# A change to a kernel

A Trainium2 kernel in raw Bass. Each change is traced through the code before it is run; then its result is given, and at the end why.

## The inputs

From the reference program:

~~~python
kernel_name = 'mk_adaln_ffn_d4_seqx_r8_fb1cd3'
~~~

The reference program's inputs, by name, type and shape:

~~~text
x: float32 [4, 256, 256]
fside_BxSxS_0: float32 [4, 256, 256]
cond_512: float32 [4, 64]
L0_cond_w: float32 [256]
L0_cond_u: float32 [256]
L0_ffn_w_gate: float32 [1024, 256]
L0_ffn_w_up: float32 [1024, 256]
L0_ffn_w_down: float32 [256, 1024]
L1_cond_w: float32 [256]
L1_cond_u: float32 [256]
L1_ffn_rw1: float32 [256, 128]
L1_ffn_rw2: float32 [128, 8]
L1_ffn_w1: float32 [8, 256, 1024]
L1_ffn_b1: float32 [8, 1024]
L1_ffn_w2: float32 [8, 1024, 256]
L1_ffn_b2: float32 [8, 256]
L2_cond_w: float32 [256]
L2_cond_u: float32 [256]
L2_ffn_wq_gate: int32 [704, 256]
L2_ffn_s_gate: float32 [704]
L2_ffn_wq_up: int32 [704, 256]
L2_ffn_s_up: float32 [704]
L2_ffn_wq_down: int32 [256, 704]
L2_ffn_s_down: float32 [256]
L3_cond_w: float32 [256]
L3_cond_u: float32 [256]
L3_ffn_ln_w: float32 [256]
L3_ffn_ln_b: float32 [256]
L3_ffn_W1: float32 [1024, 256]
L3_ffn_b1: float32 [1024]
L3_ffn_W2: float32 [256, 1024]
L3_ffn_b2: float32 [256]
~~~

## The kernel

This version passes the check below. Parts that the changes do not touch are left out, as marked.

~~~python
from contextlib import ExitStack
import concourse.bass as bass
from concourse import mybir
P = 128
ALU = mybir.AluOpType
ACT = mybir.ActivationFunctionType
F32 = mybir.dt.float32
BF16 = mybir.dt.bfloat16
I32 = mybir.dt.int32
U32 = mybir.dt.uint32
AX = mybir.AxisListType
MAGIC = 1.5 * 2.0 ** 23
def bass_adaln_ffn_stack(nc: bass.Bass, A, out: bass.AP):
    B, S, C = A["x_bsc"].shape[0], 256, 256
    NT = B * S
    T = NT // P
    KC = C // P
    L = 4
    H0 = 1024
    HC0 = H0 // P
    E = A["moe_w1"].shape[0]
    HI = A["moe_w1"].shape[2]
    IC = HI // P
    HC2 = A["q_gateT"].shape[1] // P
# ... lines 25 to 29 left out
    TILES = (2 * NT + E) // P + E
    with ExitStack() as ctx:
# ... lines 32 to 37 left out
        ek = sb("ek", [P, KC, NT])
        ekv = sb("ekv", [P, KC, NT])
        g = sb("g", [P, 2, KC, NT])
        y1 = sb("y1", [P, T, C])
        nf = sb("nf", [P, NT])
        nb = sb("nb", [P, NT])
        df = sb("df", [P, NT])
        db = sb("db", [P, NT])
        gv = sb("gv", [P, NT])
        decay = sb("decay", [P, NT + 1])
        template = sb("template", [P, NT + 1])
        ratio = sb("ratio", [P, 2, KC, NT])
        yT = sb("yT", [P, KC, NT])
        big = sb("big", [P, 16384])
        small = sb("small", [P, 1200])
        wu = sb("wu", [P, 2, L, KC])
        ew = sb("ew", [P, L, KC])
        cond = sb("cond", [P, B, A["cond"].shape[1]])
        tf = sb("tf", [P, 4, B])
        identf = sb("identf", [P, P])
        identb = sb("identb", [P, P], BF16)
        onesf = sb("onesf", [P, P])
        magic = sb("magic", [P, 2])
        w3T = sb("w3T", [P, 2, KC * H3], BF16)
        ps = [ctx.enter_context(nc.psum_tensor(f"bank{i}", [P, 512], F32)) for i in range(8)]
        wgu = big[:, 0:4096].rearrange("p (m k h) -> p m k h", m=2, k=KC)
        wd = big[:, 4096:6144].rearrange("p (c n) -> p c n", c=HC0)
        wgu_t = big[:, 6144:8192].bitcast(BF16).rearrange("p (m k h) -> p m k h", m=2, k=KC)
# ... lines 66 to 73 stand in the diff
        hT = yT[:].rearrange("p k t -> p (k t)")[:, 0:HI].rearrange("p (c t) -> p c t", c=IC)
        h1 = yT[:].rearrange("p k t -> p (k t)")[:, HI:2 * HI]
        gcT = big[0:2 * E, RING * EW:RING * EW + NT]
        yr = [y1[:], yT[:].rearrange("p k (a c) -> p (k a) c", c=C)]
        qgu = big[:, 0:2 * KC * HQ].rearrange("p (m k h) -> p m k h", m=2, k=KC)
        qd = big[:, 3072:3072 + HC2 * C].rearrange("p (c n) -> p c n", c=HC2)
        h2T = big[:, 4608:4608 + HC2 * NT].rearrange("p (c t) -> p c t", c=HC2)
        silu2 = big[:, 10752:11776].rearrange("p (b n) -> p b n", b=2)
        sdrow = big[:, 11776:12032]
        lnw = big[:, 12032:12288]
        lnb = big[:, 12288:12544]
        b1row = big[0:1, 12544:13568]
        b2row = big[0:1, 13568:13824]
        y3 = big[:, 0:2048].rearrange("p (t c) -> p t c", t=T)
        xh = big[:, 2048:4096].rearrange("p (t c) -> p t c", t=T)
        res = big[:, 4096:5120].bitcast(BF16).rearrange("p (t c) -> p t c", t=T)
# ... lines 90 to 101 left out
        ss = small[:, 0:8]
        amax = small[:, 8:16]
        r_ = small[:, 16:24]
        ax = small[:, 24:32]
        kq = small[:, 32:40]
        fx = small[:, 40:56].rearrange("p (m t) -> p m t", m=2)
        wsum = small[:, 56:59]
        wmean = small[:, 59:62]
        wscale = small[:, 62:65]
# ... lines 111 to 152 left out
        pexp = small[:, 1184:1192]
        hrT = db
        NAMES = """zeroed zero_fill ld_v ld_small ld_w ld_w3 ld_cb r1_tr y1_ready y1_tr cum_ready pos_ready
# ... lines 156 to 162 stand in the diff
            gate_ready gcT_tr gcT_ready ps1_ready ps2_ready x_l1 bias_ready l1_done clamped2 w3amax w3exp
            w3q w3t w3_copy l2_int xt2_tr sig2 y2T_ready gu2_ready silu2_ready h2_ready down2 x_l2 scaled2
            r3_tr r3_copy sig3 y3_ready var3 pow3 ln3 hq3 hq3_tr hq3T u3_ready a3_ready g3_ready q3_ready
# ... lines 166 to 173 left out
        def copy_q3T(act, sc, i):
# ... lines 175 to 177 left out
            sc.activation(q3T[:, i % 2], ps[4 + i % 2][:].bitcast(BF16).rearrange("p (c t) -> p c t", c=HC3),
                          ACT.Copy).then_inc(s["q3T_ready"], 1)
        def copy_yo(dve, ve, j):
            dve.wait_ge(s["ps2_ready"], j + 1)
# ... lines 182 to 184 left out
        def add_down(dve, ve, i):
            dve.wait_ge(s["down_ready"], i + 1)
            ve.scalar_tensor_tensor(x[:, i], ps[2 + i % 2][:, 0:C], fx[:, 1, i:i + 1], x[:, i],
                                    ALU.mult, ALU.add).then_inc(s["x_l0"], 1)
# ... lines 189 to 194 left out
        def transpose_w3(pe, te):
            pe.wait_ge(s["w3q"], 2)
            for b in range(4):
                bank = ps[b][:].bitcast(BF16)
                for j in range(8):
                    if b < 2:
                        src = w3q[:, 0, j * C + b * P:j * C + (b + 1) * P]
                    else:
                        c, k = 4 * (b - 2) + j // 2, j % 2
                        src = w3q[:, 1, k * H3 + c * P:k * H3 + (c + 1) * P]
                    ins = te.transpose(bank[:, j * P:(j + 1) * P], src, identb[:])
                ins.then_inc(s["w3t"], 1)
        def down3(pe, te, i):
# ... lines 208 to 218 left out
            te.matmul(ps[6 + i % 2][:, 0:C], onesf[0:1, :], b2row, start=False, stop=True).then_inc(s["d3_ready"], 1)
        @block.sync
        def _(sp):
            sp.dma_start(v[:], A["kT"].rearrange("(k p) t -> p k t", p=P)).then_inc(s["ld_v"], 16)
            sp.dma_start(cond[:], A["cond"].unsqueeze(0).to_broadcast([P, B, A["cond"].shape[1]])).then_inc(s["ld_small"], 16)
            sp.dma_start(wu[:], A["wu_cols"]).then_inc(s["ld_small"], 16)
            sp.dma_start(sgu, A["s_gu"]).then_inc(s["ld_small"], 16)
            sp.dma_start(yT[:], A["xT"].rearrange("(k p) t -> p k t", p=P)).then_inc(s["ld_xt"], 16)
# ... lines 227 to 234 left out
            sp.dma_start(XG.rearrange("(n p) c -> p n c", p=P),
                         zeros[:].unsqueeze(1).to_broadcast([P, TILES, C])).then_inc(s["zero_fill"], 16)
            sp.wait_ge(s["x_l0"], T)
            for e in range(E):
                if e == RING:
                    sp.wait_ge(s["table_ready"], 1)
                if e >= RING:
                    last = sp.value_load(table[0:1, 2 * TILES + e - RING:2 * TILES + e - RING + 1], min_val=1, max_val=TILES)
                    sp.wait_ge(s["ps2_ready"], last)
# ... lines 244 to 248 left out
                sp.dma_start(big[:, at + B1_AT:at + EW], A["moe_b1"][e:e + 1].to_broadcast([P, HI])).then_inc(s["ld_w"], 16)
                sp.wait_ge(s["ld_w"], 48 * (e + 1))
            sp.wait_ge(s["ratio_ready"], 2 * L)
# ... lines 252 to 255 left out
            sp.wait_ge(s["ps2_ready"], TILES)
# ... lines 257 to 269 left out
        def _(pool):
            gp = nc.gpsimd
            steps = [0]
            def link(ins):
                steps[0] += 1
                ins.then_inc(s["pool_step"], 1)
                pool.wait_ge(s["pool_step"], steps[0])
# ... lines 277 to 282 left out
            gp.memset(magic[:, 1:2], -MAGIC)
# ... lines 284 to 286 left out
            link(gp.iota(table[:, 0:TILES], pattern=[[1, TILES]], base=0, channel_multiplier=0))
            gp.tensor_copy(iota_t[:], table[:, 0:TILES])
            gp.affine_select(out=tri[:], in_=tri[:], compare_op=ALU.is_gt, fill=0.0, base=0,
                             pattern=[[1, P]], channel_multiplier=-1)
            gp.memset(reset.rearrange("p (e t) -> p e t", t=T)[:, :, 0:1], 0.0).then_inc(s["iota_done"], 1)
# ... lines 292 to 300 stand in the diff
                pool.wait_ge(s["euk_ready"], n + 1)
                if n >= 1:
                    pool.wait_ge(s["gv_used"], n)
                link(gp.tensor_tensor(g[:, l, k], g[:, l, k], ek[:, k], ALU.subtract))
                gp.tensor_tensor(gv[:], g[:, l, k], v[:, k], ALU.mult).then_inc(s["gv_ready"], 1)
            def power(i, src_sem, n, dst, src, dst_sem):
                pool.wait_ge(src_sem, n)
                gp.tensor_tensor(dst, src, pexp[:, 0:dst.shape[1]], ALU.pow).then_inc(dst_sem, 1)
# ... lines 309 to 318 stand in the diff
            for i in range(T):
                for k in range(2):
                    gp.indirect_dma_start(out=XG, out_offset=bass.IndirectOffsetOnAxis(ap=posi[:, k, i:i + 1], axis=0),
                                          in_=y1[:, i], in_offset=None).then_inc(s["scattered"], 16)
            for n in range(5, 2 * L):
                make_g(n)
            for b in range(2):
                pool.wait_ge(yg_stored[b], 16 * (TILES // 2))
            pool.wait_ge(s["crow_ready"], 1)
            pool.wait_ge(s["ps2_ready"], TILES)
            gp.indirect_dma_start(out=cb[0:E, :], out_offset=None, in_=YG,
                                  in_offset=bass.IndirectOffsetOnAxis(ap=crow_i[0:E, :], axis=0)).then_inc(s["ld_cb"], 16)
            for i in range(T):
                for k in range(2):
                    gp.indirect_dma_start(out=yr[k][:, i], out_offset=None, in_=YG,
                                          in_offset=bass.IndirectOffsetOnAxis(ap=posi[:, k, i:i + 1], axis=0))\
                      .then_inc(ld_yr[i], 16)
            power(0, s["var3"], 1, r_, ss, s["pow3"])
        @block.scalar
        def _(act):
            sc = nc.scalar
            steps = [0]
            def link(ins):
# ... lines 342 to 356 stand in the diff
            for n in range(4):
                euk(n)
            act.wait_ge(s["ld_wgu"], 32)
            act.wait_ge(s["ld_wd"], 16)
            for m in range(3):
                src = wgu[:, m] if m < 2 else wd
# ... lines 363 to 371 stand in the diff
                sc.activation(dst, src, ACT.Sign, bias=magic[:, 1:2]).then_inc(s["w_ternary"], 1)
            for i in range(T):
                act.wait_ge(s["y0_tok"], i // 2 + 1)
                sc.activation(z[:, 3 * (i // 4), (i % 4) * C:(i % 4 + 1) * C], ps[i // 2][:, (i % 2) * C:(i % 2 + 1) * C], ACT.Square,
                              accum_out=ss[:, i:i + 1]).then_inc(s["stat_sq"], 1)
            act.wait_ge(s["scale_ready"], 1)
# ... lines 378 to 406 stand in the diff
                sc.activation(yT[:, n // 2, (n % 2) * 512:(n % 2 + 1) * 512], ps[4 + n][:], ACT.Copy).then_inc(s["yT_ready"], 1)
            for h in range(2):
                act.wait_ge(s["rh_ready"], h + 1)
                sc.activation(hrT[:, h * 512:(h + 1) * 512], ps[h][:], ACT.Gelu).then_inc(s["rh_gelu"], 1)
            act.wait_ge(s["lg_shift"], 1)
            sc.activation(pr, lg, ACT.Exp).then_inc(s["lg_exp"], 1)
            for n in range(4, 2 * L):
                euk(n)
            for h in range(2):
                act.wait_ge(s["gcT_tr"], h + 1)
                sc.activation(gcT[:, h * 512:(h + 1) * 512], ps[4 + h][0:2 * E, :], ACT.Copy).then_inc(s["gcT_ready"], 1)
# ... lines 418 to 422 left out
            def copy_xT(j):
# ... lines 424 to 426 left out
                sc.activation(ygT[:, j % 2].rearrange("p k t -> p (k t)"), ps[0][:, 0:C], ACT.Copy).then_inc(s["xt_copy"], 1)
# ... lines 428 to 433 left out
            for j in range(TILES):
                if j + 1 < TILES:
                    copy_xT(j + 1)
                for h in range(2):
                    act.wait_ge(s["hb_ready"], 2 * j + h + 1)
                    sc.activation(h1[:, h * 512:(h + 1) * 512], h1[:, h * 512:(h + 1) * 512], ACT.Gelu).then_inc(s["h1_ready"], 1)
                if j + 3 < TILES:
                    load_xg(j + 3)
                if j >= 1:
                    store_yo(j - 1)
                act.wait_ge(s["hT_tr"], 2 * j + 1)
                sc.activation(hT[:, 0:4], ps[5][:].rearrange("p (c t) -> p c t", c=4), ACT.Copy).then_inc(s["hT_copy"], 1)
# ... lines 446 to 454 stand in the diff
                sc.activation(silu2[:, n % 2], ps[4 + 2 * (n % 2)][:], ACT.Silu,
                              scale=sgu[:, 0, c:c + 1]).then_inc(s["silu2_ready"], 1)
            for i in range(T):
                act.wait_ge(s["x_l2"], i + 1)
                sc.activation(y3[:, i], x[:, i], ACT.Sigmoid).then_inc(s["sig3"], 1)
            for i in range(T):
# ... lines 461 to 468 left out
                if i >= 1:
                    copy_q3T(act, sc, i - 1)
            copy_q3T(act, sc, T - 1)
        @block.vector
        def _(dve):
            ve = nc.vector
            steps = [0]
            def link(ins):
                steps[0] += 1
# ... lines 478 to 486 stand in the diff
            for n in range(4):
# ... lines 488 to 541 stand in the diff
                                 apply_absolute_value=True).then_inc(s["stat_max"], 1)
            ve.tensor_scalar(ss, ss, 1.0 / C, 1e-6, ALU.mult, ALU.add).then_inc(s["stat_tok"], 1)
            dve.wait_ge(s["stat_max"], T)
            dve.wait_ge(s["pow_ready"], 1)
            def int8_scale(c, m_in):
                link(ve.tensor_tensor(ax[:, c], amax[:, c], r_[:, c], ALU.mult))
                link(ve.tensor_scalar(ax[:, c], ax[:, c], 1e-5, None, ALU.max))
                ve.tensor_scalar(fx[:, 1, c], ax[:, c], 1.0 / 127.0, wmean[:, m_in:m_in + 1], ALU.mult, ALU.mult)
                link(ve.reciprocal(kq[:, c], ax[:, c]))
                link(ve.tensor_scalar(kq[:, c], kq[:, c], 127.0, None, ALU.mult))
# ... lines 552 to 558 stand in the diff
                                 ALU.subtract).then_inc(s["q_ready"], 1)
            for q in range(2):
                dve.wait_ge(s["q_tr"], q + 1)
# ... lines 562 to 595 stand in the diff
                dve.wait_ge(s["sig1"], 2 * b + 2)
                dve.wait_ge(s["r1_tr"], b + 1)
                yb = y1[:, 2 * b:2 * b + 2].rearrange("p t c -> p (t c)")
# ... lines 599 to 603 left out
            link(ve.tensor_reduce(rmax, l_ps, AX.X, ALU.max))
            ve.tensor_tensor(lg, l_ps, rmax.unsqueeze(2).to_broadcast([P, T, E]), ALU.subtract).then_inc(s["lg_shift"], 1)
# ... lines 606 to 646 left out
            ve.tensor_copy(table[:, 2 * TILES:], tend).then_inc(s["table_ready"], 1)
# ... lines 648 to 661 left out
            def w3_step(m, step):
# ... lines 663 to 668 left out
                elif step == 1:
                    link(ve.tensor_tensor(w3v, w3v, ex3[:, 2].unsqueeze(2).to_broadcast([P, 64, 32]), ALU.min))
                    link(ve.tensor_tensor(w3v, w3v, ex3[:, 1].unsqueeze(2).to_broadcast([P, 64, 32]), ALU.add))
                else:
                    ve.tensor_tensor(w3q[:, m].rearrange("p (n j) -> p n j", j=32), w3v,
                                     ex3[:, 1].unsqueeze(2).to_broadcast([P, 64, 32]), ALU.subtract).then_inc(s["w3q"], 1)
            def block_scales(n=64):
                link(ve.tensor_scalar(ex3[:, 0, 0:n].bitcast(I32), ex3[:, 0, 0:n].bitcast(I32), 0x7F800000, None, ALU.bitwise_and))
# ... lines 677 to 683 stand in the diff
                    dve.wait_ge(s["ps1_ready"], 2 * j + h + 1)
                    ve.tensor_tensor(h1[:, h * 512:(h + 1) * 512], ps[1 + 2 * (j % 2) + h][:],
                                     big[:, bass.ds(at + (B1_AT + h * 512), 512)], ALU.add).then_inc(s["hb_ready"], 1)
                if j >= 1:
                    copy_yo(dve, ve, j - 1)
                if j < 18:
                    ratio_step(5 + j // 6, j % 6)
# ... lines 691 to 702 left out
            ve.tensor_scalar(qgu, qgu.bitcast(I32), 128.0, None, ALU.subtract)
            ve.tensor_scalar(qd, qd.bitcast(I32), 128.0, None, ALU.subtract).then_inc(s["l2_int"], 1)
            for i in range(T):
                dve.wait_ge(ld_yr[i], 32)
                for k in range(2):
                    link(ve.scalar_tensor_tensor(x[:, i], yr[k][:, i], top[:, k, i:i + 1], x[:, i], ALU.mult, ALU.add))
                dve.wait_ge(s["bias_ready"], i + 1)
# ... lines 710 to 719 stand in the diff
            dve.wait_ge(s["ld_l3rows"], 16 * 5)
            for i in range(T):
                dve.wait_ge(s["down2"], i + 1)
                t = nf[:, (i % 2) * C:(i % 2 + 1) * C]
# ... lines 724 to 734 left out
            ve.tensor_scalar(ss, mv3[:, :, 1], 1e-5, None, ALU.add).then_inc(s["var3"], 1)
# ... lines 736 to 747 left out
            ve.tensor_tensor(hq.rearrange("p t (n j) -> p (t n) j", j=32), xh3,
                             ex3[:, 1].unsqueeze(2).to_broadcast([P, 64, 32]), ALU.subtract).then_inc(s["hq3"], 1)
# ... lines 750 to 753 left out
            for i in range(T):
# ... lines 755 to 763 left out
                ve.tensor_tensor(q3.rearrange("p (n j) -> p n j", j=32), mm,
                                 ex3[:, 1, 0:32].unsqueeze(2).to_broadcast([P, 32, 32]), ALU.subtract).then_inc(s["q3_ready"], 1)
# ... lines 766 to 769 left out
        def _(pe):
            te = nc.tensor
            pe.wait_ge(s["wabs"], 1)
            pe.wait_ge(s["consts"], 1)
            te.matmul(ps[7][:, 0:3], onesf[:], wsum, start=True, stop=True).then_inc(s["wabs_sum"], 1)
            pe.wait_ge(s["y0_ready"], KC)
            for i in range(T):
                for k in range(KC):
                    ins = te.transpose(ps[i // 2][:, (i % 2) * C + k * P:(i % 2) * C + (k + 1) * P],
# ... lines 779 to 785 stand in the diff
                    for k in range(KC):
                        ins = te.transpose(ps[4 + q][:].bitcast(BF16)[:, k * 512 + i * P:k * 512 + (i + 1) * P],
                                           q0[:, 4 * q + i, k * P:(k + 1) * P], identb[:])
                ins.then_inc(s["q_tr"], 1)
            pe.wait_ge(s["w_ternary"], 3)
            pe.wait_ge(s["qT_ready"], 2)
            def gate_up(i):
                for h in range(2):
                    n = 2 * i + h
                    if n >= 2:
                        pe.wait_ge(s["z_ready"], n - 1)
                    for m in range(2):
                        for k in range(KC):
# ... lines 799 to 824 stand in the diff
            def ratio_to_tokens(l, bank, dst_sem):
                for i in range(T):
                    for k in range(KC):
                        ins = te.transpose(ps[bank + i // 2][:, (i % 2) * C + k * P:(i % 2) * C + (k + 1) * P],
                                           ratio[:, l % 2, k, tile_cols(i)], identf[:])
                    if i % 2:
                        ins.then_inc(dst_sem, 1)
            pe.wait_ge(s["ratio_ready"], 4)
            ratio_to_tokens(1, 0, s["r1_tr"])
            pe.wait_ge(s["y1_ready"], T // 2)
            for n in range(4):
                k, h = n // 2, n % 2
                for i in range(4):
                    ins = te.transpose(ps[4 + n][:, i * P:(i + 1) * P], y1[:, 4 * h + i, k * P:(k + 1) * P], identf[:])
# ... lines 839 to 841 left out
            for h in range(2):
                for k in range(KC):
                    ins = te.matmul(ps[h][:], rw1[:, k], yT[:, k, h * 512:(h + 1) * 512], start=(k == 0), stop=(k == KC - 1))
# ... lines 845 to 852 left out
            te.matmul(ps[3][:, 128:128 + 2 * T * E], onesf[:], small[:, 320:448], start=True, stop=True).then_inc(s["cum_ready"], 1)
# ... lines 854 to 867 left out
            def down_tile(j, at):
# ... lines 869 to 875 left out
                ins.then_inc(s["ps2_ready"], 1)
# ... lines 877 to 901 left out
            down_tile(TILES - 1, before)
            transpose_w3(pe, te)
            pe.wait_ge(s["ratio_ready"], 2 * L)
            pe.wait_ge(s["yo_ready"], TILES)
# ... lines 906 to 908 left out
            pe.wait_ge(s["ld_cb"], 16)
            for i in range(T):
# ... lines 911 to 921 stand in the diff
                    pe.wait_ge(s["h2_ready"], n - 1)
                for m in range(2):
                    for k in range(KC):
                        ins = te.matmul(ps[4 + 2 * (n % 2) + m][:], qgu[:, m, k, c * P:(c + 1) * P],
                                        yT[:, k, h * 512:(h + 1) * 512], start=(k == 0), stop=(k == KC - 1))
                ins.then_inc(s["gu2_ready"], 1)
            pe.wait_ge(s["h2_ready"], 2 * HC2)
            for i in range(T):
                if i >= 2:
                    pe.wait_ge(s["x_l2"], i - 1)
                for c in range(HC2):
                    ins = te.matmul(ps[i % 2][:, 0:C], h2T[:, c, tile_cols(i)], qd[:, c], start=(c == 0), stop=(c == HC2 - 1))
# ... lines 934 to 945 left out
            for i in range(T + 1):
                if i < T:
                    for h in range(2):
# ... lines 949 to 955 left out
                        te.matmul(ps[n % 4][:], onesf[0:1, :], b1row[:, hs], start=False, stop=True).then_inc(s["u3_ready"], 1)
                if i >= 1:
                    down3(pe, te, i - 1)
def kernel(**inputs):
# ... lines 960 to 963 left out
    B, S, C = a["x"].shape
# ... lines 965 to 998 left out
    A = {n[3:]: nc.dram_tensor(n, w.shape, mybir.dt.from_np(w.dtype), kind="ExternalInput").ap()
# ... lines 1000 to 1004 left out
~~~

## The check

Each version is built for the chip and then run in the instruction-level simulator with its race detector on. The run must end, and the outputs must be finite and agree with the reference within bounds. A version can fail by a data race, a semaphore race, a deadlock, NaN or inf, wrong values, a read of memory that it has not written, or a refusal by the build. The simulator fills memory that was never written with NaN and refuses most reads of bytes that still belong to an earlier tile. The race detector takes semaphore waits and drains, with what follows from them, as order. Queue order serves between TensorE's matmuls and transposes, except in the row-tile case below; on another engine it does not order a compute instruction's write after an earlier compute instruction's read, whatever the distance. It also counts as data races, when nothing orders them, two engines on one PSUM bank and 32-partition quadrant, reads included; two matmuls from different row tiles of one tiling mode into one bank and quadrant; and two Pool instructions in which different Q7 cores both read or both write the same 16 partitions, the cores being counted from each operand's start partition. A wait on an engine's compute instruction covers its earlier compute instructions. Most reads of SBUF or PSUM bytes last written under another tensor's name are refused, padding included.

## Change 1, to the kernel above

~~~diff
--- before.py
+++ after.py
@@ -66,8 +66,12 @@
         wd_t = big[:, 8192:9216].bitcast(BF16).rearrange("p (c n) -> p c n", c=HC0)
         z = big[:, 9216:13312].rearrange("p (t h) -> p t h", t=4)
         q0T = big[:, 13312:14336].bitcast(BF16).rearrange("p (k t) -> p k t", k=KC)
-        q2 = big[:, 14336:14848].bitcast(BF16)
-        q2T = big[:, 14848:15360].bitcast(BF16).rearrange("p (c t) -> p c t", c=HC0)
+        q2 = [big[:, 14336:14848].bitcast(BF16), yT[:, 0, 0:512].bitcast(BF16)]
+        q2T = [w.bitcast(BF16).rearrange("p (c t) -> p c t", c=HC0) for w in (big[:, 14848:15360], yT[:, 1, 512:1024])]
+        q0 = yT[:, 0].bitcast(BF16).rearrange("p (t c) -> p t c", t=T)
+        squares = yT[:, 1, 0:512].bitcast(BF16)
+        den = [df[:], nf[:]]
+        inv0 = [y1[:, 4 * k:4 * k + 4].rearrange("p t c -> p (t c)") for k in range(2)]
         silu0 = big[:, 15360:16384].rearrange("p (b n) -> p b n", b=2)
         W2_AT, B1_AT = KC * HI, KC * HI + IC * C
         EW = B1_AT + HI
@@ -156,7 +160,7 @@
             table_ready crow_ready scattered xt_ready xt_copy hb_ready h1_ready hT_tr hT_copy hT_copy2 ld_b2
             yo_ready ld_xt ld_wgu ld_wd ld_x ld_router ld_l2 ld_l3rows consts iota_done
             act_step dve_step pool_step tf_sum tf_ready xt_sig ek_raw ek_ready ekv_ready clamped euk_ready
-            g_ready gv_ready gv_used ew_ready ratio_ready wabs wabs_sum wscale_ready w_ternary y0_ready
+            den_ready inv_ready gv_ready gv_used ew_ready ratio_ready wabs wabs_sum wscale_ready w_ternary y0_ready
             y0_tok stat_sq stat_max stat_tok pow_ready scale_ready q_magic q_ready q_tr qT_ready gu_ready
             silu_ready z_ready sq2 amax2 rms2_in rms2_pow scale2 q2_magic q2_ready q2_tr q2T_ready
             down_ready x_l0 xt_tr sig1 yT_ready rh_ready rh_gelu logits lg_shift lg_exp masks_ready counts
@@ -292,9 +296,9 @@
             link(gp.affine_select(out=identf[:], in_=identf[:], compare_op=ALU.not_equal, fill=1.0, base=0,
                                   pattern=[[-1, P]], channel_multiplier=1))
             gp.tensor_copy(identb[:], identf[:]).then_inc(s["consts"], 1)
-            pool.wait_ge(s["ek_ready"], 1)
             pool.wait_ge(s["ld_v"], 16)
             for k in range(KC):
+                pool.wait_ge(s["ek_ready"], k + 1)
                 gp.tensor_tensor(ekv[:, k], ek[:, k], v[:, k], ALU.mult).then_inc(s["ekv_ready"], 1)
             def make_g(n):
                 l, k = (n // KC) % 2, n % KC
@@ -309,10 +313,12 @@
             make_g(0)
             make_g(1)
             power(0, s["stat_tok"], 1, r_, ss, s["pow_ready"])
-            for q in range(2):
-                power(q, s["rms2_in"], q + 1, r_[:, 4 * q:4 * q + 4], ss[:, 4 * q:4 * q + 4], s["rms2_pow"])
-            for n in range(2, 5):
-                make_g(n)
+            make_g(2)
+            for q in range(T // 2):
+                power(q, s["rms2_in"], q + 1, r_[:, 2 * q:2 * q + 2], ss[:, 2 * q:2 * q + 2], s["rms2_pow"])
+                if q == 0:
+                    make_g(3)
+            make_g(4)
             pool.wait_ge(s["pos_ready"], 1)
             pool.wait_ge(s["y1_ready"], T // 2)
             pool.wait_ge(s["zero_fill"], 16)
@@ -342,15 +348,18 @@
                 steps[0] += 1
                 ins.then_inc(s["act_step"], 1)
                 act.wait_ge(s["act_step"], steps[0])
-            act.wait_ge(s["tf_sum"], 1)
-            sc.activation(tf[:, 1], tf[:, 0], ACT.Sigmoid).then_inc(s["tf_ready"], 1)
-            act.wait_ge(s["ld_xt"], 16)
-            sc.activation(yT[:], yT[:], ACT.Sigmoid).then_inc(s["xt_sig"], 1)
             act.wait_ge(s["ld_small"], 48)
             link(sc.activation(ew[:], wu[:, 0], ACT.Exp))
             sc.activation(ew[:], ew[:], ACT.Exp, scale=-1.0).then_inc(s["ew_ready"], 1)
-            act.wait_ge(s["ek_raw"], 1)
-            sc.activation(ek[:], ek[:], ACT.Exp).then_inc(s["ek_ready"], 1)
+            act.wait_ge(s["tf_sum"], 1)
+            sc.activation(tf[:, 1], tf[:, 0], ACT.Exp).then_inc(s["tf_ready"], 1)
+            for k in range(KC):
+                act.wait_ge(s["ek_raw"], k + 1)
+                sc.activation(ek[:, k], ek[:, k], ACT.Exp).then_inc(s["ek_ready"], 1)
+            def invert(n):
+                act.wait_ge(s["den_ready"], n + 1)
+                link(sc.activation(inv0[n % 2], den[n % 2], ACT.Ln))
+                sc.activation(inv0[n % 2], inv0[n % 2], ACT.Exp, scale=-1.0).then_inc(s["inv_ready"], 1)
             def euk(n):
                 act.wait_ge(s["clamped"], n + 1)
                 sc.activation(g[:, (n // KC) % 2, n % KC], g[:, (n // KC) % 2, n % KC], ACT.Exp).then_inc(s["euk_ready"], 1)
@@ -363,9 +372,14 @@
                 dst = wgu_t[:, m] if m < 2 else wd_t
                 ins = sc.activation(dst, src, ACT.Abs, accum_out=wsum[:, m:m + 1])
             ins.then_inc(s["wabs"], 1)
+            act.wait_ge(s["ld_xt"], 16)
+            sc.activation(yT[:], yT[:], ACT.Sigmoid).then_inc(s["xt_sig"], 1)
             act.wait_ge(s["wscale_ready"], 1)
             act.wait_ge(s["consts"], 1)
             for m in range(3):
+                if m == 1:
+                    invert(0)
+                    invert(1)
                 src = wgu[:, m] if m < 2 else wd
                 dst = wgu_t[:, m] if m < 2 else wd_t
                 link(sc.activation(src, src, ACT.Identity, bias=magic[:, 0:1], scale=wscale[:, m:m + 1]))
@@ -378,29 +392,39 @@
             for i in range(T):
                 sc.activation(z[:, 1 + i // 4, (i % 4) * C:(i % 4 + 1) * C], ps[i // 2][:, (i % 2) * C:(i % 2 + 1) * C],
                               ACT.Identity, bias=magic[:, 0:1], scale=kq[:, i:i + 1]).then_inc(s["q_magic"], 1)
-            for q in range(2):
-                for i in range(4 * q, 4 * q + 4):
-                    for h in range(2):
-                        n = 2 * i + h
-                        act.wait_ge(s["gu_ready"], n + 1)
-                        if n >= 2:
-                            act.wait_ge(s["z_ready"], n - 1)
-                        sc.activation(silu0[:, n % 2], ps[6 - 2 * (n % 2)][:], ACT.Silu,
-                                      scale=fx[:, 0, i:i + 1]).then_inc(s["silu_ready"], 1)
-                for i in range(4 * q, 4 * q + 4):
-                    act.wait_ge(s["z_ready"], 2 * i + 2)
-                    sc.activation((nf, nb, db, decay)[i % 4][:, 0:H0], z[:, i % 4], ACT.Square, accum_out=ss[:, i:i + 1]).then_inc(s["sq2"], 1)
-                act.wait_ge(s["scale2"], q + 1)
-                for i in range(4 * q, 4 * q + 4):
-                    sc.activation(z[:, i % 4], z[:, i % 4], ACT.Identity, bias=magic[:, 0:1],
-                                  scale=kq[:, i:i + 1]).then_inc(s["q2_magic"], 1)
-                    act.wait_ge(s["q2_tr"], i + 1)
-                    if i >= 1:
-                        act.wait_ge(s["down_ready"], i)
-                    sc.activation(q2T, ps[i % 2][:].bitcast(BF16).rearrange("p (c t) -> p c t", c=HC0),
-                                  ACT.Copy).then_inc(s["q2T_ready"], 1)
+            for q in range(T // 2 + 1):
+                if q < T // 2:
+                    for i in (2 * q, 2 * q + 1):
+                        for h in range(2):
+                            n = 2 * i + h
+                            act.wait_ge(s["gu_ready"], n + 1)
+                            if n >= 2:
+                                act.wait_ge(s["z_ready"], n - 1)
+                            sc.activation(silu0[:, n % 2], ps[6 - 2 * (n % 2)][:], ACT.Silu,
+                                          scale=fx[:, 0, i:i + 1]).then_inc(s["silu_ready"], 1)
+                    for i in (2 * q, 2 * q + 1):
+                        act.wait_ge(s["z_ready"], 2 * i + 2)
+                        if i >= 1:
+                            act.wait_ge(s["sq2"], i)
+                        sc.activation(squares, z[:, i % 4], ACT.Square, accum_out=ss[:, i:i + 1]).then_inc(s["sq2"], 1)
+                if q >= 1:
+                    act.wait_ge(s["scale2"], q)
+                    for i in (2 * q - 2, 2 * q - 1):
+                        sc.activation(z[:, i % 4], z[:, i % 4], ACT.Identity, bias=magic[:, 0:1],
+                                      scale=kq[:, i:i + 1]).then_inc(s["q2_magic"], 1)
+                    for i in (2 * q - 2, 2 * q - 1):
+                        act.wait_ge(s["q2_tr"], i + 1)
+                        if i >= 2:
+                            act.wait_ge(s["down_ready"], i - 1)
+                        sc.activation(q2T[i % 2], ps[i % 2][:].bitcast(BF16).rearrange("p (c t) -> p c t", c=HC0),
+                                      ACT.Copy).then_inc(s["q2T_ready"], 1)
+                if q == 1:
+                    invert(2)
+                if q == 2:
+                    invert(3)
             for i in range(T):
                 act.wait_ge(s["x_l0"], i + 1)
+                act.wait_ge(s["ratio_ready"], 4)
                 sc.activation(y1[:, i], x[:, i], ACT.Sigmoid).then_inc(s["sig1"], 1)
             for n in range(4):
                 act.wait_ge(s["y1_tr"], n + 1)
@@ -446,9 +470,9 @@
             store_yo(TILES - 1)
             for n in range(4):
                 act.wait_ge(s["xt2_tr"], n + 1)
-                sc.activation(yT[:, n // 2, (n % 2) * 512:(n % 2 + 1) * 512], ps[n][:], ACT.Sigmoid).then_inc(s["sig2"], 1)
+                sc.activation(yT[:, n % 2, (n // 2) * 512:(n // 2 + 1) * 512], ps[n][:], ACT.Sigmoid).then_inc(s["sig2"], 1)
             for n in range(2 * HC2):
-                c = n // 2
+                c = n % HC2
                 act.wait_ge(s["gu2_ready"], n + 1)
                 if n >= 2:
                     act.wait_ge(s["h2_ready"], n - 1)
@@ -478,9 +502,11 @@
                 ins.then_inc(s["dve_step"], 1)
                 dve.wait_ge(s["dve_step"], steps[0])
             dve.wait_ge(s["ld_v"], 16)
-            ve.tensor_scalar(ek[:], v[:], 30.0, None, ALU.min).then_inc(s["ek_raw"], 1)
+            for k in range(KC):
+                ve.tensor_scalar(ek[:, k], v[:, k], 30.0, None, ALU.min).then_inc(s["ek_raw"], 1)
             dve.wait_ge(s["ld_small"], 48)
-            ve.tensor_reduce(tf[:, 0], cond[:], AX.X, ALU.add).then_inc(s["tf_sum"], 1)
+            link(ve.tensor_reduce(tf[:, 0], cond[:], AX.X, ALU.add))
+            ve.tensor_scalar(tf[:, 0], tf[:, 0], -1.0, 80.0, ALU.mult, ALU.min).then_inc(s["tf_sum"], 1)
             def clamp(n):
                 l, k = n // KC, n % KC
                 ve.tensor_scalar(g[:, l % 2, k], v[:, k], wu[:, 1, l, k:k + 1], 30.0, ALU.add, ALU.min).then_inc(s["clamped"], 1)
@@ -488,54 +514,79 @@
                 clamp(n)
             link(ve.memset(template[:], 0.0))
             dve.wait_ge(s["tf_ready"], 1)
+            link(ve.tensor_scalar(tf[:, 1], tf[:, 1], 1.0, None, ALU.add))
+            link(ve.reciprocal(tf[:, 1], tf[:, 1]))
+            ve.tensor_scalar(tf[:, 0], tf[:, 1], -0.2, -0.8, ALU.mult, ALU.add)
             ve.tensor_scalar(tf[:, 3], tf[:, 1], 0.2, 0.8, ALU.mult, ALU.add)
             link(ve.tensor_scalar(tf[:, 2], tf[:, 1], 0.5, 0.5, ALU.mult, ALU.add))
             for b in range(B):
                 ins = ve.tensor_copy(template[:, b * S + 1:(b + 1) * S], tf[:, 2, b:b + 1].to_broadcast([P, S - 1]))
             link(ins)
             dve.wait_ge(s["ew_ready"], 1)
+            def scans(n, of_den):
+                l, k = n // KC, n % KC
+                if of_den:
+                    link(ve.tensor_scalar(decay[:], template[:], ew[:, l, k:k + 1], None, ALU.mult))
+                src, fwd, bwd = (ek, den[n % 2], db) if of_den else (ekv, ratio[:, l % 2, k], nb)
+                if n < KC:
+                    dve.wait_ge(s["ek_ready" if of_den else "ekv_ready"], k + 1)
+                ve.tensor_tensor_scan(fwd, decay[:, 0:NT], src[:, k], 0.0, ALU.mult, ALU.add)
+                link(ve.tensor_tensor_scan(bwd[:, ::-1], decay[:, NT:0:-1], src[:, k, ::-1], 0.0, ALU.mult, ALU.add))
+            def add_directions(n):
+                l, k = n // KC, n % KC
+                num = ratio[:, l % 2, k]
+                ve.tensor_tensor(den[n % 2], den[n % 2], db[:], ALU.add)
+                link(ve.tensor_tensor(num, num, nb[:], ALU.add))
+            def add_here(n):
+                l, k = n // KC, n % KC
+                num = ratio[:, l % 2, k]
+                dve.wait_ge(s["gv_ready"], n + 1)
+                link(ve.tensor_tensor(den[n % 2], den[n % 2], g[:, l % 2, k], ALU.add))
+                ve.tensor_scalar(den[n % 2], den[n % 2], 1e-8, None, ALU.max).then_inc(s["den_ready"], 1)
+                ve.tensor_tensor(num, num, gv[:], ALU.add).then_inc(s["gv_used"], 1)
+            def finish_ratio(n, factor):
+                l, k = n // KC, n % KC
+                num = ratio[:, l % 2, k]
+                for b in range(B):
+                    c = slice(b * S, (b + 1) * S)
+                    ins = ve.scalar_tensor_tensor(num[:, c], den[n % 2][:, c], factor[:, b:b + 1], num[:, c],
+                                                  ALU.mult, ALU.mult)
+                ins.then_inc(s["ratio_ready"], 1)
+                dve.wait_ge(s["ratio_ready"], n + 1)
+            def newton_ratio(n):
+                dve.wait_ge(s["inv_ready"], n + 1)
+                d, r = den[n % 2], inv0[n % 2]
+                link(ve.tensor_tensor(d, d, r, ALU.mult))
+                link(ve.scalar_tensor_tensor(d, d, 2.0, r, ALU.subtract, ALU.mult))
+                finish_ratio(n, tf[:, 0])
             def ratio_step(n, step):
-                l, k = n // KC, n % KC
-                if step == 0:
-                    link(ve.tensor_scalar(decay[:], template[:], ew[:, l, k:k + 1], None, ALU.mult))
-                    if n == 0:
-                        dve.wait_ge(s["ek_ready"], 1)
-                    ve.tensor_tensor_scan(df[:], decay[:, 0:NT], ek[:, k], 0.0, ALU.mult, ALU.add)
-                    link(ve.tensor_tensor_scan(db[:, ::-1], decay[:, NT:0:-1], ek[:, k, ::-1], 0.0, ALU.mult, ALU.add))
-                elif step == 1:
-                    if n < KC:
-                        dve.wait_ge(s["ekv_ready"], k + 1)
-                    ve.tensor_tensor_scan(nf[:], decay[:, 0:NT], ekv[:, k], 0.0, ALU.mult, ALU.add)
-                    link(ve.tensor_tensor_scan(nb[:, ::-1], decay[:, NT:0:-1], ekv[:, k, ::-1], 0.0, ALU.mult, ALU.add))
+                if step < 2:
+                    scans(n, step == 0)
                 elif step == 2:
-                    ve.tensor_tensor(df[:], df[:], db[:], ALU.add)
-                    link(ve.tensor_tensor(nf[:], nf[:], nb[:], ALU.add))
-                    dve.wait_ge(s["gv_ready"], n + 1)
-                    ve.tensor_tensor(df[:], df[:], g[:, l % 2, k], ALU.add)
-                    ve.tensor_tensor(nf[:], nf[:], gv[:], ALU.add).then_inc(s["gv_used"], 1)
+                    add_directions(n)
+                    add_here(n)
+                    dve.wait_ge(s["den_ready"], n + 1)
                     dve.wait_ge(s["gv_used"], n + 1)
                 elif step < 5:
                     c = slice((step - 3) * 512, (step - 2) * 512)
-                    link(ve.tensor_scalar(df[:, c], df[:, c], 1e-8, None, ALU.max))
-                    link(ve.reciprocal(df[:, c], df[:, c]))
+                    link(ve.reciprocal(den[n % 2][:, c], den[n % 2][:, c]))
                 else:
-                    for b in range(B):
-                        c = slice(b * S, (b + 1) * S)
-                        ins = ve.scalar_tensor_tensor(ratio[:, l % 2, k, c], df[:, c], tf[:, 3, b:b + 1], nf[:, c],
-                                                      ALU.mult, ALU.mult)
-                    ins.then_inc(s["ratio_ready"], 1)
-                    dve.wait_ge(s["ratio_ready"], n + 1)
-            def make_ratio(n):
-                for step in range(6):
-                    ratio_step(n, step)
-            make_ratio(0)
-            make_ratio(1)
-            dve.wait_ge(s["xt_sig"], 1)
-            for k in range(KC):
-                ve.tensor_tensor(yT[:, k], yT[:, k], ratio[:, 0, k], ALU.mult).then_inc(s["y0_ready"], 1)
-            dve.wait_ge(s["wabs_sum"], 1)
-            link(ve.tensor_scalar(wmean, ps[7][:, 0:3], 1.0 / (C * H0), 1e-5, ALU.mult, ALU.max))
-            ve.reciprocal(wscale, wmean).then_inc(s["wscale_ready"], 1)
+                    finish_ratio(n, tf[:, 3])
+            for n in range(KC):
+                scans(n, True)
+                scans(n, False)
+                add_directions(n)
+                if n == 0:
+                    dve.wait_ge(s["wabs_sum"], 1)
+                    link(ve.tensor_scalar(wmean, ps[7][:, 0:3], 1.0 / (C * H0), 1e-5, ALU.mult, ALU.max))
+                    ve.reciprocal(wscale, wmean).then_inc(s["wscale_ready"], 1)
+            add_here(0)
+            add_here(1)
+            for n in range(KC):
+                newton_ratio(n)
+                if n == 0:
+                    dve.wait_ge(s["xt_sig"], 1)
+                ve.tensor_tensor(yT[:, n], yT[:, n], ratio[:, 0, n], ALU.mult).then_inc(s["y0_ready"], 1)
             for i in range(T):
                 dve.wait_ge(s["stat_sq"], 2 * (i // 2) + 2)
                 ve.tensor_reduce(amax[:, i:i + 1], ps[i // 2][:, (i % 2) * C:(i % 2 + 1) * C], AX.X, ALU.max,
@@ -552,7 +603,6 @@
             int8_scale(slice(0, T), 1)
             ve.tensor_scalar(fx[:, 0], ax[:], 1.0 / 127.0, wmean[:, 0:1], ALU.mult, ALU.mult)
             ve.tensor_tensor(kq[:], kq[:], r_[:], ALU.mult).then_inc(s["scale_ready"], 1)
-            q0 = df[:].bitcast(BF16).rearrange("p (t c) -> p t c", t=T)
             for i in range(T):
                 dve.wait_ge(s["q_magic"], i + 1)
                 ve.tensor_scalar(q0[:, i], z[:, 1 + i // 4, (i % 4) * C:(i % 4 + 1) * C], MAGIC, None,
@@ -562,34 +612,43 @@
                 ve.tensor_copy(q0T[:, :, q * 512:(q + 1) * 512],
                                ps[4 + q][:].bitcast(BF16).rearrange("p (k t) -> p k t", k=KC)).then_inc(s["qT_ready"], 1)
             dve.wait_ge(s["ld_x"], 16)
-            for q in range(2):
-                for i in range(4 * q, 4 * q + 4):
-                    for h in range(2):
-                        n = 2 * i + h
-                        dve.wait_ge(s["silu_ready"], n + 1)
-                        ve.scalar_tensor_tensor(z[:, i % 4, h * 512:(h + 1) * 512], ps[7 - 2 * (n % 2)][:],
-                                                fx[:, 1, i:i + 1], silu0[:, n % 2], ALU.mult, ALU.mult).then_inc(s["z_ready"], 1)
-                for i in range(4 * q, 4 * q + 4):
-                    dve.wait_ge(s["z_ready"], 2 * i + 2)
-                    ve.tensor_reduce(amax[:, i:i + 1], z[:, i % 4], AX.X, ALU.max,
-                                     apply_absolute_value=True).then_inc(s["amax2"], 1)
-                c = slice(4 * q, 4 * q + 4)
-                dve.wait_ge(s["sq2"], 4 * q + 4)
-                ve.tensor_scalar(ss[:, c], ss[:, c], 1.0 / H0, 1e-6, ALU.mult, ALU.add).then_inc(s["rms2_in"], 1)
-                dve.wait_ge(s["amax2"], 4 * q + 4)
-                dve.wait_ge(s["rms2_pow"], q + 1)
-                int8_scale(c, 2)
-                ve.tensor_tensor(kq[:, c], kq[:, c], r_[:, c], ALU.mult).then_inc(s["scale2"], 1)
-                for i in range(4 * q, 4 * q + 4):
-                    dve.wait_ge(s["q2_magic"], i + 1)
-                    if i >= 1:
-                        dve.wait_ge(s["q2_tr"], i)
-                    ve.tensor_scalar(q2, z[:, i % 4], MAGIC, None, ALU.subtract).then_inc(s["q2_ready"], 1)
-                    if i > 4 * q:
-                        add_down(dve, ve, i - 1)
-                add_down(dve, ve, 4 * q + 3)
-            make_ratio(2)
-            make_ratio(3)
+            for q in range(T // 2 + 1):
+                c = slice(2 * q, 2 * q + 2)
+                if q < T // 2:
+                    for i in (2 * q, 2 * q + 1):
+                        for h in range(2):
+                            n = 2 * i + h
+                            dve.wait_ge(s["silu_ready"], n + 1)
+                            ve.scalar_tensor_tensor(z[:, i % 4, h * 512:(h + 1) * 512], ps[7 - 2 * (n % 2)][:],
+                                                    fx[:, 1, i:i + 1], silu0[:, n % 2], ALU.mult, ALU.mult).then_inc(s["z_ready"], 1)
+                    for i in (2 * q, 2 * q + 1):
+                        dve.wait_ge(s["z_ready"], 2 * i + 2)
+                        ve.tensor_reduce(amax[:, i:i + 1], z[:, i % 4], AX.X, ALU.max,
+                                         apply_absolute_value=True).then_inc(s["amax2"], 1)
+                    dve.wait_ge(s["sq2"], 2 * q + 2)
+                    ve.tensor_scalar(ss[:, c], ss[:, c], 1.0 / H0, 1e-6, ALU.mult, ALU.add).then_inc(s["rms2_in"], 1)
+                if q >= 1:
+                    for i in (2 * q - 2, 2 * q - 1):
+                        dve.wait_ge(s["q2_magic"], i + 1)
+                        if i >= 2:
+                            dve.wait_ge(s["q2_tr"], i - 1)
+                        ve.tensor_scalar(q2[i % 2], z[:, i % 4], MAGIC, None, ALU.subtract).then_inc(s["q2_ready"], 1)
+                if q < T // 2:
+                    dve.wait_ge(s["amax2"], 2 * q + 2)
+                    dve.wait_ge(s["rms2_pow"], q + 1)
+                    int8_scale(c, 2)
+                    ve.tensor_tensor(kq[:, c], kq[:, c], r_[:, c], ALU.mult).then_inc(s["scale2"], 1)
+                if q == 0 or q == 1:
+                    scans(2 + q, True)
+                    scans(2 + q, False)
+                    add_directions(2 + q)
+                if q == 0 or q == 2:
+                    add_here(2 + q // 2)
+                if q == 2 or q == 3:
+                    newton_ratio(q)
+                if q >= 1:
+                    add_down(dve, ve, 2 * q - 2)
+                    add_down(dve, ve, 2 * q - 1)
             for n in range(4, 2 * L):
                 clamp(n)
             for b in range(T // 2):
@@ -677,7 +736,8 @@
                 link(ve.tensor_scalar(ex3[:, 0, 0:n], ex3[:, 0, 0:n], 2.0 ** -120, None, ALU.max))
                 ve.tensor_scalar(ex3[:, 1, 0:n], ex3[:, 0, 0:n], MAGIC / 64.0, None, ALU.mult)
                 link(ve.tensor_scalar(ex3[:, 2, 0:n], ex3[:, 0, 0:n], 127.0 / 64.0, None, ALU.mult))
-            make_ratio(4)
+            for step in range(6):
+                ratio_step(4, step)
             for j in range(TILES):
                 at = dve.value_load(table[0:1, j:j + 1], min_val=0, max_val=(RING - 1) * EW)
                 for h in range(2):
@@ -710,10 +770,10 @@
                 ve.tensor_tensor(x[:, i], x[:, i], ps[i % 4][:, 0:C], ALU.add).then_inc(s["l1_done"], 1)
             for n in range(4):
                 dve.wait_ge(s["sig2"], n + 1)
-                c = slice((n % 2) * 512, (n % 2 + 1) * 512)
-                ve.tensor_tensor(yT[:, n // 2, c], yT[:, n // 2, c], ratio[:, 0, n // 2, c], ALU.mult).then_inc(s["y2T_ready"], 1)
+                c = slice((n // 2) * 512, (n // 2 + 1) * 512)
+                ve.tensor_tensor(yT[:, n % 2, c], yT[:, n % 2, c], ratio[:, 0, n % 2, c], ALU.mult).then_inc(s["y2T_ready"], 1)
             for n in range(2 * HC2):
-                c, h = n // 2, n % 2
+                c, h = n % HC2, n // HC2
                 dve.wait_ge(s["silu2_ready"], n + 1)
                 ve.scalar_tensor_tensor(h2T[:, c, h * 512:(h + 1) * 512], ps[5 + 2 * (n % 2)][:], sgu[:, 1, c:c + 1],
                                         silu2[:, n % 2], ALU.mult, ALU.mult).then_inc(s["h2_ready"], 1)
@@ -779,7 +839,6 @@
                                        yT[:, k, tile_cols(i)], identf[:])
                 if i % 2:
                     ins.then_inc(s["y0_tok"], 1)
-            q0 = df[:].bitcast(BF16).rearrange("p (t c) -> p t c", t=T)
             for q in range(2):
                 for i in range(4):
                     pe.wait_ge(s["q_ready"], 4 * q + i + 1)
@@ -799,26 +858,30 @@
                             ins = te.matmul(ps[6 + m - 2 * (n % 2)][:], q0T[:, k, tile_cols(i)],
                                             wgu_t[:, m, k, h * 512:(h + 1) * 512], start=(k == 0), stop=(k == KC - 1))
                     ins.then_inc(s["gu_ready"], 1)
-            for q in range(2):
-                for i in range(4 * q, 4 * q + 4):
-                    gate_up(i)
-                for i in range(4 * q, 4 * q + 4):
-                    pe.wait_ge(s["q2_ready"], i + 1)
-                    if i >= 2:
-                        pe.wait_ge(s["q2T_ready"], i - 1)
-                    for c in range(HC0):
-                        ins = te.transpose(ps[i % 2][:].bitcast(BF16)[:, c * P:(c + 1) * P],
-                                           q2[:, c * P:(c + 1) * P], identb[:])
-                    ins.then_inc(s["q2_tr"], 1)
-                    pe.wait_ge(s["q2T_ready"], i + 1)
-                    if i >= 2:
-                        pe.wait_ge(s["x_l0"], i - 1)
-                    for c in range(HC0):
-                        ins = te.matmul(ps[2 + i % 2][:, 0:C], q2T[:, c], wd_t[:, c], start=(c == 0), stop=(c == HC0 - 1))
-                    ins.then_inc(s["down_ready"], 1)
+            for q in range(T // 2 + 1):
+                if q < T // 2:
+                    gate_up(2 * q)
+                    gate_up(2 * q + 1)
+                if q >= 1:
+                    for i in (2 * q - 2, 2 * q - 1):
+                        pe.wait_ge(s["q2_ready"], i + 1)
+                        if i >= 2:
+                            pe.wait_ge(s["q2T_ready"], i - 1)
+                        for c in range(HC0):
+                            ins = te.transpose(ps[i % 2][:].bitcast(BF16)[:, c * P:(c + 1) * P],
+                                               q2[i % 2][:, c * P:(c + 1) * P], identb[:])
+                        ins.then_inc(s["q2_tr"], 1)
+                    for i in (2 * q - 2, 2 * q - 1):
+                        pe.wait_ge(s["q2T_ready"], i + 1)
+                        if i >= 2:
+                            pe.wait_ge(s["x_l0"], i - 1)
+                        for c in range(HC0):
+                            ins = te.matmul(ps[2 + i % 2][:, 0:C], q2T[i % 2][:, c], wd_t[:, c], start=(c == 0), stop=(c == HC0 - 1))
+                        ins.then_inc(s["down_ready"], 1)
             def transpose_x(dst_sem):
                 for n in range(4):
-                    k, h = n // 2, n % 2
+                    h, k = n // 2, n % 2
+                    pe.wait_ge(s["l1_done"], 4 * h + 4)
                     for i in range(4):
                         ins = te.transpose(ps[n][:, i * P:(i + 1) * P], x[:, 4 * h + i, k * P:(k + 1) * P], identf[:])
                     ins.then_inc(dst_sem, 1)
@@ -911,11 +974,10 @@
                 if i >= 4:
                     pe.wait_ge(s["l1_done"], i - 3)
                 te.matmul(ps[i % 4][:, 0:C], gcT[:, tile_cols(i)], cb[:], start=True, stop=True).then_inc(s["bias_ready"], 1)
-            pe.wait_ge(s["l1_done"], T)
             transpose_x(s["xt2_tr"])
             pe.wait_ge(s["l2_int"], 1)
             for n in range(2 * HC2):
-                c, h = n // 2, n % 2
+                c, h = n % HC2, n // HC2
                 if n < 2:
                     pe.wait_ge(s["y2T_ready"], 4)
                 else:
~~~

### Trace

1. The diff, in its order.
 - Views: `q2` and `q2T` become pairs; `q0`, `squares` and the second `q2`/`q2T` slots alias `yT`; `den=[df,nf]`; `inv0` aliases `y1`.
 - Semaphores: `g_ready` leaves, `den_ready` and `inv_ready` enter.
 - Pool: `ekv` waits per k; `power` runs on four pairs; `make_g(2)` and `make_g(3)` are interleaved.
 - ACT start: Exp replaces Sigmoid for `tf`; `ek` per k; `invert` does Ln then Exp(-1); the `yT` Sigmoid moves later.
 - ACT layer 0: a five-trip pair pipeline with `invert(2)`, `invert(3)`; `y1` Sigmoid waits `ratio_ready` 4; layer 2 order changes.
 - DVE: `scans`, `add_directions`, `add_here`, `newton_ratio`; the pair pipeline; `make_ratio(2)` and `make_ratio(3)` move inside it; layer 2 indices change.
 - PE: the pair pipeline; `transpose_x` waits `l1_done` `4 * h + 4` in place of T; layer 2 order changes.

2. Start-up arithmetic. `tf[:,0]` becomes min(-sum, 80), Exp, plus 1, reciprocal: a sigmoid without overflow. `newton_ratio` forms (d·r-2)·r, the negated Newton step, and `finish_ratio` multiplies by `tf[:,0]` = -0.2σ-0.8, so the signs cancel. `den` is at least 1e-8 and `ek` inputs are at most 30, so Ln stays finite.

3. Do the shared scan buffers race on DVE? `scans` links its second scan, which covers the first; `add_directions` links the `num` add, which covers the read of `db`. `num + gv` in `add_here` is not waited on at once, but the link on `d*r` in `newton_ratio` follows it on DVE and covers it before `finish_ratio`. `decay` for n=1 is written after the links of n=0.

4. Is `inv0` safe? `invert(2)` rewrites `inv0[0]` after `den_ready` 3, which DVE raises after `newton_ratio(0)` finished. The `y1` Sigmoid later writes those bytes after `act.wait_ge(s["ratio_ready"], 4)`, which closes it.

5. The `yT` aliases. `q0[:,0]` is written after `q_magic` 1; ACT reached that after `y0_tok` 4, so every PE read of `yT` is done. `q2[1]` covers q0 tokens 0 to 3; DVE has waited `q_tr` 2. `squares` is guarded by `act.wait_ge(s["sq2"], i)`. All views are under the name `yT`, as are the later writers. The later copy into `yT` follows `x_l0` 8. No fault there.

6. Does the pair pipeline deadlock? At q=0 DVE raises `rms2_in` 1, Pool (after `make_g(2)`, needing `gv_used` 2) raises `rms2_pow` 1, DVE raises `scale2` 1 and runs `add_here(2)` on `gv_ready` 3. Pool's `make_g(3)` needs `gv_used` 3, met there. At q=1 ACT reaches `invert(2)` with `den_ready` 3 already up. At q=2 DVE runs `add_here(3)` (`gv_ready` 4), then `newton_ratio(2)` on `inv_ready` 3; ACT's q=1 tail gave it. `invert(3)` needs `den_ready` 4, raised before it; DVE's q=3 gets `inv_ready` 4. Progress holds.

7. Do the pipeline's slots hold? Matmul i=2 waits `x_l0` 1; q2T copy i=2 waits `down_ready` 1; q2 i=2 waits `q2_tr` 1. The write of z slot 0 for i=4 comes after the links of `int8_scale` at q=1, which cover the q2 read for i=0. Banks: gate/up in 4 to 7, transposes in 0 and 1, down in 2 and 3.

8. What follows the pipeline on PE? `pe.wait_ge(s["ratio_ready"], 4)`, then `ratio_to_tokens(1, 0, s["r1_tr"])`, which writes `ps[bank + i // 2]`: banks 0, 0, 1, 1, 2, 2, 3, 3. Banks 2 and 3 held the down results of tokens 6 and 7, which DVE reads by `add_down` from `ps[2 + i % 2][:, 0:C]`. Does the wait cover those reads?
 - Before the change `make_ratio(2)` and `make_ratio(3)` followed all `add_down` calls, so `ratio_ready` 4 implied them.
 - Now `newton_ratio(3)` runs at q=3 and raises `ratio_ready` to 4. `add_down(6)` and `add_down(7)` run at q=4, the last trip.
 - PE's last wait on `x_l0` is at the matmul for i=7: `x_l0` at least 6, covering tokens 0 to 5 only.
 - The printed lines from the matmul loop to this call hold only the two function definitions and the `ratio_ready` wait.
 - So DVE's `add_down(6)`, released by `down_ready` 7, reads bank 2 columns 0:256, and PE's transpose for i=4 writes those columns with nothing between. Bank 3 for token 7 and i=6 is the same.
 The Trainium skill's PSUM page says a PE write and a VectorE read of one bank and quadrant must be guarded by a semaphore; this pair has none.

9. A second place: `transpose_x` after the bias matmuls. Bias i uses `ps[i % 4]` and waits `l1_done` i-3; i=4 to 7 refill banks 0 to 3, the last wait being 4. DVE reads bank 0 for token 4 and then raises `l1_done` to 5. `transpose_x` n=0 now waits only `l1_done` 4 and writes `ps[0]`. That wait does not cover the read for token 4; n=1 on bank 1 has the same gap with token 5. The removed `pe.wait_ge(s["l1_done"], T)` carried that order. For h=1 the wait is 8, which is enough.

10. Remaining places. Layer 2: `yT[:, n % 2, (n // 2) * 512...]` matches `transpose_x` (k = n % 2, h = n // 2); c and h agree on ACT, DVE and PE, and `y2T_ready` 4 precedes all matmuls. `ratio_step` n=5 to 7 writes `num` at step 1; slot 1 was read by r1 transposes, and DVE has waited `r1_tr`. Nothing more turns up.

11. Weighing. No build refusal or deadlock shows in the printed lines. The first fault met is the bank 2 and 3 pair of step 8, unordered on every schedule; step 9 adds a second unordered pair later. Whatever values result, the race detector should stop the run first. The forecast is a data race.

Verdict before the run: it fails with a data race (chance of passing: 3 in 100).

### Result

The version failed with a data race.

~~~text
PsumBankConflict: PSUM bank conflict (core 0): DVE READ(bank2) and the earlier PE WRITE(bank2) both use PSUM bank 2, partitions 0-31, and nothing orders them: the earlier instruction is PE instruction #236 and engine DVE is only synchronized with PE instructions through #217.
Prior Instruction I-3063 :  PE Matmult out=[dt.float32@bank2_set+256:[[512, 128], [1, 128]]] in=[dt.float32@identf_set:[[128, 128], [1, 128]], dt.float32@ratio_set+2688:[[4096, 128], [1, 128]]] start_tensor_calc=True stop_tensor_calc=True is_transpose=True tile_size=(128, 128) tile_position=(0, 0) 
Current Instruction I-1389 : DVE TensorScalarPtr wait:S[down_ready]>=7 out=[dt.float32@x_set+1536:[[2048, 128], [1, 256]]] in=[dt.float32@bank2_set:[[512, 128], [1, 256]], dt.float32@small_set+54:[[1200, 128], [1, 1]], dt.float32@x_set+1536:[[2048, 128], [1, 256]]] op0=AluOpType.mult reverse0=False op1=AluOpType.add reverse1=False apply_transpose=False is_tensor_scalar_addr=False is_scalar_tensor_tensor=True is_tensor_tensor_scan=False negate_second_output=False  update:S[x_l0]++1
~~~

## Trying a fix

Step 8 found this fault: PE instruction #236 is the bank 2 transpose at column 256, from `ratio_to_tokens`, and DVE I-1389 is `add_down(6)` behind `down_ready` 7. PE needs `x_l0` T first. Step 9's `l1_done` slip needs 5 and 6 for banks 0 and 1.

~~~diff
--- before.py
+++ after.py
@@ -882,5 +882,5 @@
                 for n in range(4):
                     h, k = n // 2, n % 2
-                    pe.wait_ge(s["l1_done"], 4 * h + 4)
+                    pe.wait_ge(s["l1_done"], min(4 * h + 5 + k, T))
                     for i in range(4):
                         ins = te.transpose(ps[n][:, i * P:(i + 1) * P], x[:, 4 * h + i, k * P:(k + 1) * P], identf[:])
@@ -894,4 +894,5 @@
                         ins.then_inc(dst_sem, 1)
             pe.wait_ge(s["ratio_ready"], 4)
+            pe.wait_ge(s["x_l0"], T)
             ratio_to_tokens(1, 0, s["r1_tr"])
             pe.wait_ge(s["y1_ready"], T // 2)
~~~

`x_l0` 8 follows both last down reads and needs only `down_ready` 8, already issued, so no deadlock arises. The second wait asks for 5, 6, 8, 8: each bank is drained, and `l1_done` 6 also covers the DVE reads of tokens 4 and 5 in `yT[:, 1]` before the second Sigmoid. What remains is a fault in left-out lines, such as a buffer shared with `nf`, or a value outside its bound. Chance of passing: 86 in 100.

The patched version passed the check.

The run confirms that the two waits together pass the check; it was not run on a chip. The patch cures the fault and keeps the pipeline. The `x_l0` wait also holds back the transposes for i=0 to 3, which touch only banks 0 and 1, so their overlap with the last `add_down` calls is given up; before i=4 it would do. No run tested the `l1_done` line alone, so it is not proven.

## Why change 1 failed

The message's rule decides: two engines on one bank and quadrant need order, whatever the columns. Before the change `make_ratio(3)` came after the q loop on DVE, so `ratio_ready` 4 covered every `add_down`.

A chip can be harmed: the PSUM page of the Trainium skill says such an overlap raises `PSUM_COLLISION` and mostly returns wrong data, and i=4 may overwrite a result not yet read (not run).

The trace in hindsight. The forecast was right, and step 8 decided it. Its pair for bank 2 was i=4; the message names i=5, k=0 of the same loop, the same missing wait. Step 10 is wrong that nothing more turns up. The second Sigmoid of layer 2 (n=1) now writes `yT[:, 1, 0:512]`, where `yr[1]` holds tokens 4 and 5. In change 1 it follows only `l1_done` 4, through `xt2_tr` 2, so neither the gathers of those tokens nor the DVE reads of them are ordered before it. The removed wait for `l1_done` T covered both, and the patch's wait for 6 covers them again. No run reached this fault.

The stop settles the doubt of step 8 only. Step 9, banks 0 and 1 after `l1_done` 4, was not run to. The code supports it: the read for token 4 raises `l1_done` to 5. The patched version asks for 5 and 6 there, so it lacks that fault, but its pass does not show that the check would have stopped at the old wait.

To carry over. When a block that raises a semaphore is moved earlier on its engine, or the count of a wait is lowered, list what each wait on that semaphore used to cover. Check each PSUM bank and each SBUF buffer that the waiter, or an engine released by it, touches next against the accesses that the wait no longer covers.
